# A change to a kernel

A Trainium2 kernel in raw Bass. Each change is traced through the code before it is run; then its result is given, and at the end why.

## The inputs

From the reference program:

~~~python
kernel_name = 'mk_cond_resid_d2_seqx_r2_5c0246'
~~~

The reference program's inputs, by name, type and shape:

~~~text
x: float32 [64, 128, 512]
cond_1024: float32 [64, 512]
L0_cond_W_f: float32 [512, 512]
L0_cond_b_f: float32 [512]
L0_cond_W_i: float32 [512, 512]
L0_cond_b_i: float32 [512]
L0_cond_W_h: float32 [512, 512]
L0_cond_b_h: float32 [512]
L1_cond_W_z: float32 [512, 512]
L1_cond_U_z: float32 [512, 512]
L1_cond_C_z: float32 [512, 512]
L1_cond_b_z: float32 [512]
L1_cond_W_r: float32 [512, 512]
L1_cond_U_r: float32 [512, 512]
L1_cond_C_r: float32 [512, 512]
L1_cond_b_r: float32 [512]
L1_cond_W: float32 [512, 512]
L1_cond_U: float32 [512, 512]
L1_cond_C: float32 [512, 512]
L1_cond_b: float32 [512]
~~~

## The kernel

This version passes the check below. Parts that the changes do not touch are left out, as marked.

~~~python
from contextlib import ExitStack
import concourse.bass as bass
from concourse import mybir
F32 = mybir.dt.float32
F32R = mybir.dt.float32r
F16 = mybir.dt.float16
BF16 = mybir.dt.bfloat16
I32 = mybir.dt.int32
ALU = mybir.AluOpType
ACT = mybir.ActivationFunctionType
AX = mybir.AxisListType
P = 128
KT = 4
B = 64
T = 128
NCH = 16
BC = B // NCH
TC = T // NCH
NQ = 2 * NCH
EPS = 1e-8
HS = 2.0 ** 14
EXPONENT = 0x7F800000
FLOOR = 2.0 ** -90
FLOOR1 = 2.0 ** -40
WIDE = 3
EARLY = NCH - 2
# ... lines 27 to 36 stand in the diff
    ctx = ExitStack()
    with ctx:
        def sb(name, n, dt=F32):
            return ctx.enter_context(nc.sbuf_tensor(name, [P, n], dt))
        def sem(name):
            return ctx.enter_context(nc.semaphore(name))
        x1d = nc.dram_tensor("x1_scratch", [P, KT, NCH, BC * T], F32, kind="Internal").ap()
        w_at = -(-nc.sbuf_base // 32) * 32
        W = sb("W", 3 * 2 * KT * 512, F32R)[:, :].rearrange("p (g h k n) -> p g h k n", g=3, h=2, k=KT)
        WF = W.bitcast(F32)
        xs_at = -(-nc.sbuf_base // 32) * 32
        XS = sb("XS", 2 * 2 * KT * 512, F32R)[:, :].rearrange("p (s h k n) -> p s h k n", s=2, h=2, k=KT)
        XF = XS.bitcast(F32)
        wh_at = -(-nc.sbuf_base // 32) * 32
        WH1 = sb("WH1", 3 * 2 * KT * 512, F16)[:, :].rearrange("p (g h k n) -> p g h k n", g=3, h=2, k=KT)
# ... lines 52 to 58 stand in the diff
        XH = [over(f"XH{i}", xs_at + 16384 + 8192 * i, 4096, F16).rearrange("p (h k n) -> p h k n", h=2, k=KT) for i in range(2)]
        x1c = [AR[:, 0:2048], AR[:, 2048:4096]]
        Fb = [AR[:, 4096:5120], AR[:, 5120:6144]]
        Ib = [AR[:, 6144:7168], AR[:, 7168:8192]]
        Gb = [AR[:, 8192:9216], AR[:, 9216:10240]]
        Eb = AR[:, 10240:11264]
        MK = AR[:, 11264:11776]
        W2 = over("W2", w_at, 12288, F16).rearrange("p (i h k n) -> p i h k n", i=3, h=2, k=KT)
        U = over("U", w_at + 24576, 12288, F16).rearrange("p (g h k n) -> p g h k n", g=3, h=2, k=KT)
        CW = over("CW", w_at + 24576, 6144).rearrange("p (g k n) -> p g k n", g=3, k=KT)
        XB = [a.rearrange("p (h k n) -> p h k n", h=2, k=KT) for a in (stage[1].bitcast(F16), over("XB1", xs_at + 16384, 4096, F16))]
        XP = [a.rearrange("p (g e n) -> p g e n", g=3, e=KT) for a in (over("XP0", wh_at, 6144), AR[:, 0:6144])]
        YL = AR[:, 6144:8192].rearrange("p (t e b) -> p t e b", t=TC, e=KT)
# ... lines 72 to 83 stand in the diff
        (rg, zg, hg, rf, zc, t1, *two_each) = [ST[:, i * KT * B:(i + 1) * KT * B].rearrange("p (e b) -> p e b", e=KT)
                                               for i in range(10)]
        hn, Hst = two_each[0:2], two_each[2:4]
        xbuf = [raw01[:, 2048:4096], ST[:, 0:2048], raw01[:, 0:2048]]
        HL, RL = (sb(n, 2 * KT * B, F16)[:, :].rearrange("p (e s b) -> p e s b", e=KT, s=2) for n in ("HL", "RL"))
        hhi, hlo, rhi, rlo = HL[:, :, 0], HL[:, :, 1], RL[:, :, 0], RL[:, :, 1]
        ps = [ctx.enter_context(nc.psum_tensor(f"ps{i}", [P, 512], F32)) for i in range(8)]
        W1F, W1I, W1H, UZ, UR, UH, CR, CZ, WR, WZ, CH, WH = range(12)
        staged = [*w1, *u2, c2[1], c2[0], w2[1], w2[0], c2[2], w2[2]]
# ... lines 93 to 95 left out
        X1, W1S, REST, XS0 = 6, 7, 10, 11
# ... lines 97 to 111 left out
        def by_k(a):
            return a.rearrange("p (k n) -> p k n", k=KT)
# ... lines 114 to 119 left out
        W2_ORDER = (1, 0, 2)
# ... lines 121 to 134 left out
        def scale(i):
            return slice(i, i + 1)
# ... lines 137 to 145 left out
        d_x1r = [sem(f"d_x1r_{i}") for i in range(4)]
# ... lines 147 to 150 left out
        s_w1hi, s_w1lo, s_x0hi, s_x0lo = sem("w1hi"), sem("w1lo"), sem("x0hi"), sem("x0lo")
        s_xhi, s_xlo = sem("xhi"), sem("xlo")
        s_exp, s_inv, s_up, s_dn = (sem(n) for n in ("exp", "inv", "up", "dn"))
        s_maxw, s_allw, s_maxx, s_allx, s_rest, s_restall = (sem(n) for n in ("max_w", "all_w", "max_x", "all_x", "rest", "rest_all"))
        s_maxh, s_allh, s_bound = sem("max_w1h"), sem("all_w1h"), sem("bound")
        s_w1xhi, s_w1xlo, s_dx, s_bx, s_dx1 = (sem(n) for n in ("w1x_hi", "w1x_lo", "dx", "bx", "dx1"))
        s_shi, s_slo = sem("split_hi"), sem("split_lo")
        s_mm = [sem(f"mm{g}") for g in range(3)]
        s_sig = [sem("sig_f"), sem("sig_i")]
        s_gs, s_fe, s_ni, s_lnf, s_lng = (sem(n) for n in ("gs", "fe", "ni", "ln_f", "ln_g"))
        s_scanl, s_arg, s_expl, s_exps = (sem(n) for n in ("scan_l", "arg", "exp_l", "exp_s"))
        s_s, s_scanh, s_h0, s_px, s_x1 = (sem(n) for n in ("s", "scan_h", "h0", "plus_x", "x1"))
        s_cmm, s_v = sem("c_mm"), sem("v")
        s_ehi, s_elo = sem("early_hi"), sem("early_lo")
        s_late = sem("late")
        s_lasthi, s_lastlo = sem("last_hi"), sem("last_lo")
# ... lines 167 to 172 stand in the diff
        s_zc, s_z, s_zch, s_hh, s_t1 = (sem(n) for n in ("zc_", "z", "zch", "hh", "t1_"))
        s_hhi, s_H, s_hlo, s_hn, s_y = (sem(n) for n in ("hhi", "H", "hlo", "hn_", "y"))
        def pair_order(q):
            if q == 0:
                return ((0, 0), (0, 1), (1, 0), (1, 1), (2, 0), (2, 1))
# ... lines 178 to 194 left out
        def wait_bank(e, *group):
            if place[group] >= 8:
                e.wait_ge(*emptied(place[group] - 8))
        def slot(n):
            return slice((n % 2) * 512, (n % 2 + 1) * 512)
# ... lines 200 to 229 stand in the diff
        def raw_rows(j, e, a, b):
            return raw[j % 4].rearrange("p (e n t) -> p e n t", e=KT, t=TC)[:, e, a * BC:b * BC]
        def by_step(a, n):
            return a.rearrange("p (n t) -> p t n", n=n)
        def chunks(j):
            return slice(0, CE * TC if j < 2 else 512)
        def x1_split(j, h, e):
            v, y = raw[j % 4][:, e * 512:(e + 1) * 512], XB[j % 2][:, h, e]
# ... lines 238 to 243 stand in the diff
        def late_dst(h, j, c):
            return XB[j][:, h, :, c * 32:(c + 1) * 32]
        def two(a, h):
            return a[:, 2 * h:2 * h + 2]
        block = ctx.enter_context(nc.Block())
        @block.sync
        def _(sp):
            def load_w1(i):
                g, half = W1_ORDER[i]
                sp.dma_start(half256(stage_k(g), half), half256(by_k(staged[g]), half)).then_inc(d_w1[i], 16)
            def load_stage(n):
                sp.dma_start(stage_at(n), staged[n]).then_inc(d_stage[n], 16)
            load_w1(0)
            for i, k in enumerate((0, 2)):
                sp.dma_start(xbuf[0][:, k * 512:(k + 2) * 512], x[0][:, k * 512:(k + 2) * 512]).then_inc(d_x0[i], 16)
# ... lines 259 to 272 left out
            for q in range(NQ):
# ... lines 274 to 291 left out
                if q in (2 * EARLY - 1, 2 * EARLY + 2):
                    a, b = (0, EARLY - 2) if q < 2 * EARLY else (EARLY - 2, EARLY)
                    sp.wait_ge(s_slo, 10)
                    for c in (b - 2, b - 1):
                        sp.wait_ge(d_x1d[c % 2], 16 * (c // 2 + 1))
                    load_early(0, a, b)
                if q == 2 * EARLY + 2:
                    sp.wait_ge(s_xlo, NCH - 2)
                    load_early(1, 0, EARLY)
            store_x1(NCH - 1)
            sp.wait_ge(s_px, 2)
            sp.wait_ge(d_x1d[0], 16 * (NCH // 2))
            sp.wait_ge(d_x1d[1], 16 * (NCH // 2))
            def load_x1(j):
                sp.dma_start(raw[j % 4].rearrange("p (m t) -> p m t", t=TC),
# ... lines 307 to 312 stand in the diff
                    sp.dma_start(out[j], raw[j % 4]).then_inc(d_out[j % 4], 16)
# ... lines 314 to 319 stand in the diff
                        sp.wait_ge(s_y, TC * j + tt + 1)
                        sp.dma_start(out[j].rearrange("p (t n) -> p t n", t=TC)[:, a:tt + 1],
                                     YL[:, a:tt + 1].rearrange("p t e b -> p t (e b)")).then_inc(d_last[tt], 16)
            for j in range(NCH - 5, NCH - 1):
                sp.wait_ge(d_out[j % 4], 16 * (j // 4 + 1))
            for tt in LAST:
                sp.wait_ge(d_last[tt], 16)
        @block.scalar
        def _(act):
            def w1_hi(i):
                g, half = W1_ORDER[i]
                act.wait_ge(d_w1[i], 16)
                act.activation(half256(W[:, g, 0], half), half256(stage_k(g), half), ACT.Copy).then_inc(s_w1hi, 1)
# ... lines 333 to 349 left out
            def w1x_hi(i):
                g = W1_SPLIT[i]
                act.wait_ge(s_up, scaled(W1S + g))
                act.activation(WH1[:, g, 0], stage_k(g), ACT.Copy, scale=up[:, scale(W1S + g)]).then_inc(s_w1xhi, 1)
            def magnitudes(r):
# ... lines 355 to 357 left out
                act.activation(split_place(r)[:, 0], stage_k(SPLIT[r]), ACT.Abs, accum_out=mx[:, scale(r)]).then_inc(s_maxw, 1)
            def split_hi(r, half):
                k = slice(2 * half, 2 * half + 2)
                act.wait_ge(s_up, scaled(r))
                act.activation(split_place(r)[:, 0, k], stage_k(SPLIT[r])[:, k], ACT.Copy, scale=up[:, scale(r)]).then_inc(s_shi, 1)
            def early_hi():
                act.wait_ge(d_early[0], 2 * 16 * KT)
                act.wait_ge(s_slo, 12)
                act.wait_ge(s_up, scaled(X1))
# ... lines 367 to 383 stand in the diff
                    e = n % KT
                    if n == 0:
                        act.wait_ge(d_b1, 16)
                    c = q // 2
# ... lines 388 to 390 left out
                    act.wait_ge(s_mm[0], n + 1)
                    if q >= 2:
                        act.wait_ge(s_scanl, q - 1)
                    act.activation(F[:, slot(n)], ps[bank(0, n)][:, :], ACT.Sigmoid,
                                   bias=B1[:, 0, e:e + 1], scale=back[0]).then_inc(s_sig[0], 1)
                    act.wait_ge(s_mm[1], n + 1)
# ... lines 397 to 464 left out
            for j, c in LATE:
                act.wait_ge(s_late, c - EARLY + 1)
                if j == 1:
                    act.wait_ge(s_mm[2], 4 * (NCH - 1))
                act.activation(late_dst(0, j, c), late_src(j, c), ACT.Copy, scale=up[:, scale(X1)]).then_inc(s_lasthi, 1)
            for e in range(KT):
                x1_hi(1, e)
            for t in range(T):
                j, tt = divmod(t, TC)
                u = t - 1
                if t == 0:
                    act.wait_ge(s_xpa, 12)
                    act.wait_ge(s_xpb, KT * (B_ORDER.index(0) + 1))
                    act.activation(zg, XP[0][:, 0, :, 0:B], ACT.Sigmoid).then_inc(s_z, 1)
                    act.wait_ge(s_xpb, KT * (B_ORDER.index(2) + 1))
                    for h in range(2):
                        act.activation(two(hg, h), two(XP[0][:, 2, :, 0:B], h), ACT.Tanh).then_inc(s_hh, 1)
                    act.wait_ge(s_t1, 2)
                else:
# ... lines 484 to 492 stand in the diff
                    act.wait_ge(s_H, u + 1)
# ... lines 494 to 501 stand in the diff
            def w1_lo(i):
                g, half = W1_ORDER[i]
                dve.wait_ge(s_w1hi, i + 1)
                dve.tensor_tensor(half256(W[:, g, 1], half), half256(stage_k(g), half), half256(WF[:, g, 0], half),
                                  ALU.subtract).then_inc(s_w1lo, 1)
            w1_lo(0)
            for i, k in enumerate((0, 2)):
                dve.wait_ge(s_x0hi, i + 1)
                dve.tensor_tensor(XS[:, 0, 1, k:k + 2], by_k(xbuf[0])[:, k:k + 2], XF[:, 0, 0, k:k + 2],
                                  ALU.subtract).then_inc(s_x0lo, 1)
            for i in range(1, 6):
                w1_lo(i)
            def w1h_largest():
                dve.tensor_reduce(mx[:, scale(W1S + 2)], stage_at(W1H), AX.X, ALU.max, apply_absolute_value=True).then_inc(s_maxh, 1)
# ... lines 516 to 594 left out
            def x_lo(c):
                dve.wait_ge(s_xhi, c)
                if c < WIDE:
                    dve.tensor_tensor(XS[:, c % 2, 1], by_k(xbuf[c % 3]), XF[:, c % 2, 0], ALU.subtract).then_inc(s_xlo, 1)
                else:
                    dve.scalar_tensor_tensor(out=XH[c % 2][:, 1], in0=by_k(xbuf[c % 3]), scalar=up[:, scale(XS0 + c)],
                                             in1=XH[c % 2][:, 0], op0=ALU.mult, op1=ALU.subtract).then_inc(s_xlo, 1)
            def exponent(i):
# ... lines 603 to 605 left out
                elif i == X1:
                    dve.wait_ge(s_bound, 5)
                elif i >= XS0:
                    dve.wait_ge(s_allx, i - XS0 + 1)
                else:
                    dve.wait_ge(s_allw, i - W1S + 1 if i >= W1S else i + 3)
                dve.tensor_scalar(ee[:, c].bitcast(I32), ag[:, c].bitcast(I32), EXPONENT, None, ALU.bitwise_and).then_inc(s_exp, 1)
# ... lines 613 to 623 stand in the diff
                    dve.wait_ge(s_up, n)
                    dve.tensor_scalar(bx[:, i - XS0], B1[:, 2], up[:, scale(W1S + 2)], up[:, c], ALU.mult, ALU.mult).then_inc(s_bx, 1)
# ... lines 626 to 631 stand in the diff
                dve.tensor_scalar(bound[:, 3:4], ag[:, scale(W1S + 2)], 2.0 * KT * P, 2.0, ALU.mult, ALU.add).then_inc(s_bound, 1)
                dve.wait_ge(s_restall, 1)
                dve.tensor_scalar(bound[:, 0:1], ag[:, scale(REST)], 2.0, None, ALU.mult).then_inc(s_bound, 1)
                dve.wait_ge(s_bound, 3)
                dve.tensor_tensor(bound[:, 1:2], bound[:, 2:3], bound[:, 3:4], ALU.mult).then_inc(s_bound, 1)
                dve.wait_ge(s_bound, 4)
                dve.tensor_tensor(ag[:, scale(X1)], bound[:, 1:2], bound[:, 0:1], ALU.add).then_inc(s_bound, 1)
            def w1x_lo(i):
                g = W1_SPLIT[i]
                dve.wait_ge(s_w1xhi, i + 1)
                dve.scalar_tensor_tensor(out=WH1[:, g, 1], in0=stage_k(g), scalar=up[:, scale(W1S + g)], in1=WH1[:, g, 0],
                                         op0=ALU.mult, op1=ALU.subtract).then_inc(s_w1xlo, 1)
            def split_lo(r, half):
                k = slice(2 * half, 2 * half + 2)
                dve.wait_ge(s_shi, 2 * r + half + 1)
                dve.scalar_tensor_tensor(out=split_place(r)[:, 1, k], in0=stage_k(SPLIT[r])[:, k], scalar=up[:, scale(r)],
                                         in1=split_place(r)[:, 0, k], op0=ALU.mult, op1=ALU.subtract).then_inc(s_slo, 1)
            def early_lo():
                for e in range(KT):
                    dve.wait_ge(s_ehi, e + 1)
# ... lines 652 to 662 stand in the diff
                dve.wait_ge(s_cmm, C_ORDER.index(g) + 1)
                for e in range(KT):
                    op = dve.tensor_scalar(V[:, g, e], ps[bank("v", g)][:, e * B:(e + 1) * B], B2[:, g, e:e + 1], None, ALU.add)
                    if e == KT - 1:
                        op.then_inc(s_v, 1)
# ... lines 668 to 708 left out
            def evacuate_b(n):
                g, e = B_ORDER[n // KT], n % KT
                gi = W2_ORDER.index(g)
# ... lines 712 to 723 left out
            def late_lo(i):
                j, c = LATE[i]
                dve.wait_ge(s_lasthi, i + 1)
                dve.scalar_tensor_tensor(out=late_dst(1, j, c), in0=late_src(j, c), scalar=up[:, scale(X1)],
                                         in1=late_dst(0, j, c), op0=ALU.mult, op1=ALU.subtract).then_inc(s_lastlo, 1)
# ... lines 729 to 735 left out
                evacuate_b(n)
            for e in range(3):
                x1_lo(1, e)
            for n in range(4, 8):
                evacuate_b(n)
# ... lines 741 to 788 stand in the diff
                    op.then_inc(s_high, 1)
                    dve.wait_ge(s_high, count)
                    op = dve.scalar_tensor_tensor(out=o, in0=src[:, :, B:], scalar=dn[:, scale(3 + g)], in1=o,
                                                  op0=ALU.mult, op1=ALU.add)
                op.then_inc(s_done, 1)
            for t in range(T):
                j, tt = divmod(t, TC)
                Hp, Hn = Hst[(t + 1) % 2], Hst[t % 2]
                u = t - 1
                if t == 0:
                    for h in range(2):
                        dve.wait_ge(s_hh, h + 1)
                        dve.wait_ge(s_z, 1)
                        dve.scalar_tensor_tensor(out=two(Hn, h), in0=two(hg, h), scalar=HS, in1=two(zg, h),
                                                 op0=ALU.mult, op1=ALU.mult).then_inc(s_t1, 1)
# ... lines 804 to 827 left out
                for h in range(2):
# ... lines 829 to 831 left out
                    dve.scalar_tensor_tensor(out=two(t1, h), in0=two(hg, h), scalar=HS, in1=two(zg, h),
                                             op0=ALU.mult, op1=ALU.mult).then_inc(s_t1, 1)
                if t < T - 1:
                    for h in range(2):
# ... lines 836 to 838 left out
                        dve.tensor_tensor(two(hhi, h), two(t1, h), two(zc, h), ALU.add).then_inc(s_hhi, 1)
# ... lines 840 to 843 left out
                    dve.wait_ge(s_hn, t - 1)
                dve.tensor_tensor(Hn, t1, zc, ALU.add).then_inc(s_H, 1)
                if t < T - 1:
                    dve.wait_ge(s_hhi, 2 * t + 2)
# ... lines 848 to 855 stand in the diff
                              raw[(NCH - 1) % 4].rearrange("p (e n t) -> p t e n", e=KT, t=TC)[:, TC - 1],
                              hn[(T - 1) % 2], ALU.add).then_inc(s_y, 1)
        @block.tensor
        def _(pe):
            zeros = HL.rearrange("p e s b -> p (e s b)")
            pe.wait_ge(s_hzero, 1)
            for n in range(WARM):
                pe.matmul(ps[7][:, :], zeros[:, 0:P], zeros, start=True, stop=True)
# ... lines 864 to 905 left out
            def second_weights(gi, wp, k, e):
                return W2[:, gi, wp, k, e * P:(e + 1) * P]
# ... lines 908 to 922 left out
            for i in range(12):
# ... lines 924 to 926 left out
                for n in range(12):
                    (wp, xp), k = PRODUCTS[n // KT], n % KT
                    if i == 0 and n == 0:
                        pe.wait_ge(s_lasthi, 2)
                    if i == 0 and n == 2 * KT:
                        pe.wait_ge(s_lastlo, 2)
                    op = pe.matmul(ps[bank("b", i // KT)][:, e * 64:(e + 1) * 64], second_weights(W2_ORDER.index(g), wp, k, e),
# ... lines 934 to 959 stand in the diff
                per = 2 * B if joint else B
                for kk in (0, 1):
                    if s_hi is not None:
                        pe.wait_ge(s_hi, 2 * t + kk - 1)
                    for e in range(KT):
                        for k in (2 * kk, 2 * kk + 1):
# ... lines 966 to 1015 left out
        def _(pool):
# ... lines 1017 to 1030 left out
            for q in range(2, NQ, 2):
# ... lines 1032 to 1041 left out
                if c - 1 not in DIRECT:
                    pool.wait_ge(d_add[(c - 1) % 2], 16 * ((c - 1) // 2 + 1))
                    pool.wait_ge(s_scanh, 2 * q)
                    pool.dma_start(x1c[(c - 1) % 2], HB[(c - 1) % 2], accum_op=ALU.add).then_inc(d_sum[(c - 1) % 2], 16)
            pool.wait_ge(s_slo, 10)
            pool.wait_ge(s_xlo, NCH - 2)
            for j, c in LATE:
                pool.wait_ge(s_late, c - EARLY + 1)
                pool.tensor_copy(raw[j].rearrange("p (e n) -> p e n", e=KT)[:, :, c * 32:(c + 1) * 32], late_src(j, c)).then_inc(s_lateraw, 1)
            for t in range(T):
                j, tt = divmod(t, TC)
                if t:
                    pool.wait_ge(s_zc, t)
                    pool.wait_ge(*((s_H, t - 1) if t > 1 else (s_t1, 2)))
                    pool.tensor_tensor(zc, zc, Hst[(t + 1) % 2], ALU.mult).then_inc(s_zch, 1)
                if t < T - 1:
                    if j == 0 and tt == 0:
# ... lines 1059 to 1065 stand in the diff
def kernel(**inputs):
    import numpy as np
    import concourse.bacc as bacc
    from concourse.bass_utils import run_bass_kernel_spmd as run
    a = {k: np.asarray(v) for k, v in inputs.items()}
    f32 = np.float32
    tile = lambda w: np.ascontiguousarray(w.reshape(KT, P, 512).transpose(1, 0, 2).reshape(P, KT * 512))
    bias = lambda *b: np.ascontiguousarray(np.stack([v.reshape(KT, P) for v in b]).transpose(2, 0, 1))
# ... lines 1074 to 1093 left out
    last = y[-1].reshape(P, TC, KT, B).transpose(3, 1, 2, 0).reshape(B, TC, KT * P)
    return np.concatenate([first, last], axis=1)
~~~

## The check

Each version is built for the chip and then run in the instruction-level simulator with its race detector on. The run must end, and the outputs must be finite and agree with the reference within bounds. A version can fail by a data race, a semaphore race, a deadlock, NaN or inf, wrong values, a read of memory that it has not written, or a refusal by the build. The simulator fills memory that was never written with NaN and refuses most reads of bytes that still belong to an earlier tile.

## Change 1, to the kernel above

~~~diff
--- before.py
+++ after.py
@@ -27,10 +27,11 @@
 LOOK = 4
 LAST_LOOK = 9
 PARTS = TC // 2
-FILL = 18
 WARM = 14
-JOINT = T - 2 * TC
-RESET = 1
+JOINT = 2 * TC
+QUICK = 4
+TURNS = 7
+SUMS = (6, 8, 17)
 LAST = (3, 6, 7)
 PRODUCTS = ((0, 0), (1, 0), (0, 1))
 def build(nc, x, cond, w1, b1, w2, u2, c2, b2, out):
@@ -52,7 +53,7 @@
         def over(name, offset, n, dt=F32):
             return nc.alloc_sbuf_tensor_at(name, [P, n], dt, offset=offset)[:, :]
         raw01 = sb("raw01", 2 * 2048)
-        AR = sb("AR", 16640)
+        AR = sb("AR", 16768)
         stage = [AR[:, 12288:14336], AR[:, 14336:16384]]
         raw = [stage[0], raw01[:, 0:2048], raw01[:, 2048:4096], over("raw3", xs_at + 8192, 2048)]
         HB = [over("HB0", xs_at, 2048), over("HB1", xs_at + 8192, 2048)]
@@ -72,12 +73,20 @@
         Lb = sb("Lb", 8 * 129)[:, :]
         Ls = Lb.rearrange("p (s t) -> p s t", t=129)
         LT = AR[:, 11776:12288].rearrange("p (c j r t) -> p c j r t", c=2, j=2, t=TC)
+        SW = [a.rearrange("p (h k n) -> p h k n", h=2, k=KT)
+              for a in (over("SW0", xs_at, 4096, F16), AR[:, 8192:10240].bitcast(F16), AR[:, 10240:12288].bitcast(F16))]
+        sw_from = [AR[:, 6144:8192], over("SWfrom", xs_at + 24576, 2048), AR[:, 6144:8192]]
+        XT = [a.rearrange("p (h m k n) -> p h m k n", h=2, m=3, k=2)
+              for a in (over("XT0", xs_at + 24576, 3072, F16), AR[:, 6144:7680].bitcast(F16))]
+        Y1, Y2 = over("Y1", xs_at + 24576 + 6144, 512), AR[:, 7680:8192]
+        TA, TB = (Lb[:, i * 512:(i + 1) * 512].rearrange("p (k n) -> p k n", k=2) for i in range(2))
+        DV = AR[:, 16384:16768].rearrange("p (g e b) -> p g e b", g=3, e=2)
         CT = sb("CT", KT * B)[:, :].rearrange("p (k b) -> p k b", k=KT)
         B1 = sb("B1", 12)[:, :].rearrange("p (g e) -> p g e", g=3)
         B2 = sb("B2", 12)[:, :].rearrange("p (g e) -> p g e", g=3)
         V = sb("V", 12 * B)[:, :].rearrange("p (g e b) -> p g e b", g=3, e=KT)
         mx, ag, ee, er, up, dn = (sb(n, 11 + NCH) for n in ("mx", "ag", "ee", "er", "up", "dn"))
-        dx1, bound = sb("dx1", 3), sb("bound", 4)
+        dx1, ux1, bound = sb("dx1", 3), sb("ux1", 3), sb("bound", 4)
         dx = sb("dx", 3 * NCH)[:, :].rearrange("p (c g) -> p c g", g=3)
         bx = sb("bx", KT * NCH)[:, :].rearrange("p (c e) -> p c e", e=KT)
         ST = sb("ST", 10 * KT * B)
@@ -167,6 +176,9 @@
         s_pa, s_xpa, s_pb, s_xpb = sem("prj_a"), sem("xp_a"), sem("prj_b"), sem("xp_b")
         s_x1hi, s_x1lo = sem("x1hi"), sem("x1lo")
         s_prj, s_xp = sem("prj"), sem("xp")
+        d_sw, s_sws, s_swhi, s_swlo = [sem(f"d_sw_{i}") for i in range(3)], sem("sw_sums"), sem("sw_hi"), sem("sw_lo")
+        s_xs, s_ux1, s_dv = sem("x1_sums"), sem("ux1"), sem("dv")
+        s_xa, s_prev, s_predv = sem("xp_by_act"), sem("v_in_bank"), sem("dv_in_bank")
         s_R, s_Z, s_C = sem("R"), sem("Z"), sem("C")
         s_rh, s_pr, s_zh, s_pz, s_ch, s_pc = (sem(n) for n in ("r_high", "prer_", "z_high", "prez_", "c_high", "preh_"))
         s_r, s_rhi, s_rf, s_rlo = (sem(n) for n in ("r", "rhi", "rf_", "rlo"))
@@ -200,30 +212,64 @@
         def segments(n):
             return range(4 * (n % 2), 4 * (n % 2) + 4)
         R, C, Z, PB = (0, 1), (2, 3), 4, (5, 6, 7)
-        def fills(j, part=None):
-            return [(j, part, g, e, n % KT, *PRODUCTS[n // KT], n) for g in W2_ORDER for e in range(KT) for n in range(3 * KT)]
+        def by_seven(j):
+            return QUICK <= j < NCH - 1
+        turns = []
+        for j in range(1, NCH - 1):
+            turns += [(j, g, m) for g in W2_ORDER for m in range(TURNS if by_seven(j) else KT)]
+        turns += [(NCH - 1, g, part) for part in range(PARTS) for g in W2_ORDER]
+        def turn(j, g, m):
+            return turns.index((j, g, m))
+        def products_of(i):
+            return 3 * KT * (KT if turns[i][0] == NCH - 1 else 1)
+        def of_seven(i, *ms):
+            return 0 <= i < len(turns) and by_seven(turns[i][0]) and turns[i][2] in ms
+        def turns_of(j):
+            return [i for i in range(len(turns)) if turns[i][0] == j]
+        def by_act(i):
+            return of_seven(i, 0, 4)
+        xp_count, xa_count = [], []
+        for i in range(len(turns)):
+            xp_count.append((xp_count[-1] if i else 0) + (0 if by_act(i) else 2 if turns[i][0] == NCH - 1 else 1))
+            xa_count.append((xa_count[-1] if i else 0) + by_act(i))
+        def preloads(i, m):
+            return sum(of_seven(n, m) for n in range(i + 1))
+        def bank_ready(i):
+            if of_seven(i, 1):
+                return s_prev, preloads(i, 1)
+            if of_seven(i, 3):
+                return s_predv, preloads(i, 3)
+            return (s_xa, xa_count[i - 3]) if by_act(i - 3) else (s_xp, xp_count[i - 3])
         def fills_of_step(t):
             j, tt = divmod(t, TC)
             if j < NCH - 2:
-                return fills(j + 1)[FILL * tt:FILL * (tt + 1)]
-            todo = [item for part in range(PARTS) for item in fills(NCH - 1, part)]
+                todo = [(i, n) for i in turns_of(j + 1) for n in range(products_of(i))]
+                return todo[len(todo) * tt // TC:len(todo) * (tt + 1) // TC]
+            todo = [(i, n) for i in turns_of(NCH - 1) for n in range(products_of(i))]
             i, n = t - TC * (NCH - 2), 2 * TC - 2
             return todo[len(todo) * i // n:len(todo) * (i + 1) // n] if i < n else []
         def look(t):
-            return LOOK if t < TC * (NCH - 2) else LAST_LOOK
-        def number(j, part, g, e):
-            if part is None:
-                return 12 * (j - 1) + KT * W2_ORDER.index(g) + e
-            return 12 * (NCH - 2) + 3 * part + W2_ORDER.index(g)
-        def xp_after(i):
-            return i + 1 + max(0, i + 1 - 12 * (NCH - 2))
+            j = t // TC
+            return LAST_LOOK if j >= NCH - 2 else 2 * LOOK if by_seven(j + 1) else LOOK
+        def complete(items):
+            return [i for i, n in items if n == products_of(i) - 1]
+        def done_first(t):
+            return complete(fills_of_step(t)[:look(t)]) if t >= 0 else []
+        def done_second(t):
+            return complete(fills_of_step(t)[look(t):]) if t >= 0 else []
         def xp_ready(t, g):
             j, tt = divmod(t, TC)
             if j < NCH - 1:
-                return xp_after(number(j, None, g, KT - 1))
-            return xp_after(number(j, tt // 2, g, KT - 1)) - (1 - tt % 2)
+                return xp_count[turn(j, g, TURNS - 1 if by_seven(j) else KT - 1)]
+            return xp_count[turn(j, g, tt // 2)] - (1 - tt % 2)
+        def halves_of(j):
+            return sum(TURNS if by_seven(c) else KT for c in range(1, j + 1))
+        BLOCKS = (1, 0, 3, 4, 5, 2, 6)
+        SUM_ORDER = (3, 0, 6, 2)
+        def summed(j, m):
+            return 4 * (j - QUICK) + SUM_ORDER.index(m) + 1
         def is_joint(t, g):
-            return t < JOINT and g != RESET
+            return t < JOINT and g == 0
         CE = EARLY * BC
         def x1_rows(j, e, a, b):
             return x1d[:, e, a:b].rearrange("p c (b j t) -> p (c b) j t", j=NCH, t=TC)[:, :, j]
@@ -238,6 +284,20 @@
             if j < NCH - 1:
                 return v[:, chunks(j)], y[:, chunks(j)]
             return by_step(v, B), y.rearrange("p (t n) -> p t n", t=TC)
+        def blocks_of(j, m):
+            y, z = XB[j % 2].rearrange("p h k (u n) -> p h k u n", u=2), XT[j % 2]
+            return {0: (TB, z[:, :, 0]), 1: (x1_block(j, 0, 0), y[:, :, 0:2, 0]), 2: (TB, y[:, :, 0:2, 1]), 3: (TA, z[:, :, 1]),
+                    4: (x1_block(j, 1, 0), y[:, :, 2:4, 0]), 5: (x1_block(j, 1, 1), y[:, :, 2:4, 1]), 6: (TA, z[:, :, 2])}[m]
+        def x1_block(j, kk, half):
+            return raw[j % 4].rearrange("p (k n t) -> p k n t", k=KT, t=TC)[:, 2 * kk:2 * kk + 2, :, 4 * half:4 * half + 4]
+        def by_4(a):
+            return a.rearrange("p (n t) -> p n t", t=TC // 2)
+        def by_k4(a):
+            return a.rearrange("p k (n t) -> p k n t", t=TC // 2)
+        def by_e(a):
+            return a.rearrange("p (e n) -> p e n", e=2)
+        def xp_block(j, g, ee, half):
+            return XP[j % 2][:, g, 2 * ee:2 * ee + 2].rearrange("p e (u n) -> p e u n", u=2)[:, :, half]
         LATE = [(j, c) for j in range(2) for c in (EARLY, EARLY + 1)]
         def late_src(j, c):
             return LT[:, c % 2, j].rearrange("p (e b) t -> p e (b t)", e=KT)
@@ -307,6 +367,11 @@
                              x1d.rearrange("p e c (b j t) -> p (e c b) j t", j=NCH, t=TC)[:, :, j]).then_inc(d_x1r[j % 4], 16)
             load_x1(2)
             load_x1(3)
+            def load_sw(i):
+                sp.dma_start(sw_from[i], staged[(WR, WZ, WH)[i]]).then_inc(d_sw[i], 16)
+            load_sw(0)
+            sp.wait_ge(s_mm[2], 4 * NCH)
+            load_sw(1)
             for j in range(NCH):
                 if j < NCH - 1:
                     sp.wait_ge(s_y, TC * (j + 1))
@@ -314,6 +379,9 @@
                     if j + 4 < NCH:
                         sp.wait_ge(d_out[j % 4], 16 * (j // 4 + 1))
                         load_x1(j + 4)
+                    if j == 0:
+                        sp.wait_ge(s_swlo, KT)
+                        load_sw(2)
                 else:
                     for i, tt in enumerate(LAST):
                         a = LAST[i - 1] + 1 if i else 0
@@ -367,17 +435,55 @@
                 for e in range(KT):
                     v, high = x1_split(0, 0, e)
                     act.activation(high, v, ACT.Copy, scale=up[:, scale(X1)]).then_inc(s_ehi, 1)
-            def x1_hi(j, e):
-                if e == 0:
+            def x1_hi(j, i):
+                if i == 0:
                     act.wait_ge(*((d_x1r[j % 4], 16 * ((j + 2) // 4)) if j > 1 else (d_early[1], 16 * KT)))
                     if j == 1:
                         act.wait_ge(s_mm[2], 4 * (NCH - 1))
                     elif j == 2:
                         act.wait_ge(s_pb, 3)
                     else:
-                        act.wait_ge(s_prj, 12 * (j - 2))
-                v, high = x1_split(j, 0, e)
+                        act.wait_ge(s_prj, turns_of(j - 2)[-1] + 1)
+                if by_seven(j):
+                    m = BLOCKS[i]
+                    if m in SUM_ORDER:
+                        act.wait_ge(s_xs, summed(j, m))
+                    v, halves = blocks_of(j, m)
+                    if m in SUM_ORDER:
+                        act.activation(halves[:, 0], v, ACT.Copy, scale=up[:, scale(X1)]).then_inc(s_x1hi, 1)
+                        return
+                    for k in range(2):
+                        op = act.activation(by_4(halves[:, 0, k]), v[:, k], ACT.Copy, scale=up[:, scale(X1)])
+                    op.then_inc(s_x1hi, 1)
+                    return
+                v, high = x1_split(j, 0, i)
                 act.activation(high, v, ACT.Copy, scale=up[:, scale(X1)]).then_inc(s_x1hi, 1)
+            def sw_hi(i, k):
+                act.wait_ge(s_sws, 4 * (i + 1))
+                act.activation(SW[i][:, 0, k], by_k(sw_from[i])[:, k], ACT.Copy, scale=up[:, scale(i)]).then_inc(s_swhi, 1)
+            def put(i, v, done):
+                g = turns[i][1]
+                gi = W2_ORDER.index(g)
+                act.activation(by_4(ps[PB[i % 3]][:, :]),
+                               v.rearrange("p e b -> p (e b)").unsqueeze(2).to_broadcast([P, 2 * B, TC // 2]), ACT.Copy, scale=ux1[:, gi:gi + 1]).then_inc(done, 1)
+            def put_v(i):
+                act.wait_ge(s_ux1, 1)
+                act.wait_ge(s_xp, xp_count[i - 3])
+                put(i, V[:, turns[i][1], 0:2], s_prev)
+            def take(i):
+                j, g, m = turns[i]
+                gi = W2_ORDER.index(g)
+                act.wait_ge(s_prj, i + 1)
+                if m == 4:
+                    act.activation(xp_block(j, g, 0, 0), by_e(ps[PB[i % 3]][:, :]), ACT.Copy, scale=dx1[:, gi:gi + 1]).then_inc(s_xa, 1)
+                    return
+                if of_seven(i - 1, 6):
+                    act.wait_ge(s_xp, xp_count[i - 1])
+                act.wait_ge(s_dv, 1)
+                act.wait_ge(s_dx1, 1)
+                act.activation(Y1, ps[PB[i % 3]][:, :], ACT.Copy, scale=dx1[:, gi:gi + 1]).then_inc(s_xa, 1)
+                act.wait_ge(s_xa, xa_count[i])
+                put(i + 3, DV[:, g], s_predv)
             def sigmoids(q):
                 F, I = Fb[q % 2], Ib[q % 2]
                 for n in (2 * q, 2 * q + 1):
@@ -484,9 +590,18 @@
                     for h in range(2):
                         act.wait_ge(s_pr, 2 * u + h + 1)
                         act.activation(two(rg, h), two(rg, h), ACT.Sigmoid).then_inc(s_r, 1)
+                    for i in done_second(t - 1):
+                        if of_seven(i + 3, 1):
+                            put_v(i + 3)
+                    for i in done_first(t):
+                        if by_act(i):
+                            take(i)
                     act.wait_ge(s_pz, u + 1)
                     act.activation(zc, zg, ACT.Sigmoid, scale=-1.0).then_inc(s_zc, 1)
                     act.activation(zg, zg, ACT.Sigmoid).then_inc(s_z, 1)
+                    for i in done_first(t):
+                        if of_seven(i + 3, 1):
+                            put_v(i + 3)
                     for h in range(2):
                         act.wait_ge(s_pc, 2 * u + h + 1)
                         act.activation(two(hg, h), two(hg, h), ACT.Tanh).then_inc(s_hh, 1)
@@ -494,8 +609,17 @@
                 if t >= 2:
                     act.wait_ge(s_y, t - 1)
                 act.activation(hn[t % 2], Hst[t % 2], ACT.Copy, scale=1.0 / HS).then_inc(s_hn, 1)
-                if 2 <= tt < 6 and j + 2 < NCH:
+                for i in done_second(t):
+                    if by_act(i):
+                        take(i)
+                if by_seven(j + 2):
+                    if tt < TURNS:
+                        x1_hi(j + 2, tt)
+                elif 2 <= tt < 6 and j + 2 < NCH:
                     x1_hi(j + 2, tt - 2)
+                for i in range(3):
+                    if 2 <= t - SUMS[i] < 2 + KT:
+                        sw_hi(i, t - SUMS[i] - 2)
         @block.vector
         def _(dve):
             dve.memset(HL, 0.0).then_inc(s_hzero, 1)
@@ -613,11 +737,12 @@
                 dve.tensor_scalar(er[:, c].bitcast(I32), ag[:, c].bitcast(I32), EXPONENT, EXPONENT,
                                   ALU.bitwise_and, ALU.bitwise_xor).then_inc(s_inv, 1)
                 dve.wait_ge(s_exp, n)
-                f = 2.0 ** -14 / (HS if 3 <= i < 6 else 1)
-                least = FLOOR1 if i >= W1S else FLOOR
+                room = 4.0 if i < 3 or i == X1 else 1.0
+                f = room * 2.0 ** -14 / (HS if 3 <= i < 6 else 1)
+                least = FLOOR if 3 <= i < 6 else FLOOR1
                 dve.tensor_scalar(dn[:, c], ee[:, c], least, f, ALU.max, ALU.mult).then_inc(s_dn, 1)
                 dve.wait_ge(s_inv, n)
-                dve.tensor_scalar(up[:, c], er[:, c], 2.0 / least, 2.0 ** 13, ALU.min, ALU.mult).then_inc(s_up, 1)
+                dve.tensor_scalar(up[:, c], er[:, c], 2.0 / least, 2.0 ** 13 / room, ALU.min, ALU.mult).then_inc(s_up, 1)
                 if i >= XS0:
                     dve.wait_ge(s_dn, n)
                     dve.tensor_scalar(dx[:, i - XS0], dn[:, W1S:W1S + 3], dn[:, c], None, ALU.mult).then_inc(s_dx, 1)
@@ -626,6 +751,8 @@
                 if i == X1:
                     dve.wait_ge(s_dn, n)
                     dve.tensor_scalar(dx1[:, :], dn[:, 0:3], dn[:, c], None, ALU.mult).then_inc(s_dx1, 1)
+                    dve.wait_ge(s_up, n)
+                    dve.tensor_scalar(ux1[:, :], up[:, 0:3], up[:, c], None, ALU.mult).then_inc(s_ux1, 1)
             def x1_bound():
                 dve.wait_ge(s_allx, NCH)
                 dve.tensor_reduce(bound[:, 2:3], ag[:, XS0:XS0 + NCH], AX.X, ALU.max).then_inc(s_bound, 1)
@@ -652,11 +779,50 @@
                     (v, high), (_, low) = x1_split(0, 0, e), x1_split(0, 1, e)
                     dve.scalar_tensor_tensor(out=low, in0=v, scalar=up[:, scale(X1)], in1=high,
                                              op0=ALU.mult, op1=ALU.subtract).then_inc(s_elo, 1)
-            def x1_lo(j, e):
-                dve.wait_ge(s_x1hi, KT * (j - 1) + e + 1)
-                (v, high), (_, low) = x1_split(j, 0, e), x1_split(j, 1, e)
+            def x1_lo(j, i):
+                dve.wait_ge(s_x1hi, halves_of(j - 1) + i + 1)
+                if by_seven(j):
+                    v, halves = blocks_of(j, BLOCKS[i])
+                    high, low = halves[:, 0], halves[:, 1]
+                    if BLOCKS[i] not in SUM_ORDER:
+                        for k in range(2):
+                            op = dve.scalar_tensor_tensor(out=by_4(low[:, k]), in0=v[:, k], scalar=up[:, scale(X1)],
+                                                          in1=by_4(high[:, k]), op0=ALU.mult, op1=ALU.subtract)
+                        op.then_inc(s_x1lo, 1)
+                        return
+                else:
+                    (v, high), (_, low) = x1_split(j, 0, i), x1_split(j, 1, i)
                 dve.scalar_tensor_tensor(out=low, in0=v, scalar=up[:, scale(X1)], in1=high,
                                          op0=ALU.mult, op1=ALU.subtract).then_inc(s_x1lo, 1)
+            def x1_sum(j, m):
+                n = summed(j, m)
+                if m == 3:
+                    dve.wait_ge(d_x1r[j % 4], 16 * ((j + 2) // 4))
+                else:
+                    dve.wait_ge(s_xs, n - 1)
+                o, a, b, op = {3: (TA, x1_block(j, 1, 1), x1_block(j, 0, 1), ALU.subtract),
+                               0: (TB, by_k4(TA), x1_block(j, 0, 0), ALU.add),
+                               6: (TA, x1_block(j, 1, 0), by_k4(TB), ALU.subtract),
+                               2: (TB, x1_block(j, 0, 1), x1_block(j, 0, 0), ALU.subtract)}[m]
+                for k in range(2):
+                    last = dve.tensor_tensor(by_4(o[:, k]), a[:, k], b[:, k], op)
+                last.then_inc(s_xs, 1)
+            def sw_sums(i, part):
+                a11, a21, a12, a22 = (by_k(sw_from[i])[:, 2 * k:2 * k + 2, 256 * e:256 * e + 256] for k in range(2) for e in range(2))
+                if part == 0:
+                    dve.wait_ge(d_sw[i], 16)
+                    dve.tensor_tensor(a22, a21, a22, ALU.add).then_inc(s_sws, 1)
+                    dve.wait_ge(s_sws, 4 * i + 1)
+                    dve.tensor_tensor(a21, a11, a21, ALU.subtract).then_inc(s_sws, 1)
+                else:
+                    dve.wait_ge(s_sws, 4 * i + 2)
+                    dve.tensor_tensor(a11, a22, a11, ALU.subtract).then_inc(s_sws, 1)
+                    dve.wait_ge(s_sws, 4 * i + 3)
+                    dve.tensor_tensor(a12, a12, a11, ALU.subtract).then_inc(s_sws, 1)
+            def sw_lo(i, k):
+                dve.wait_ge(s_swhi, KT * i + k + 1)
+                dve.scalar_tensor_tensor(out=SW[i][:, 1, k], in0=by_k(sw_from[i])[:, k], scalar=up[:, scale(i)],
+                                         in1=SW[i][:, 0, k], op0=ALU.mult, op1=ALU.subtract).then_inc(s_swlo, 1)
             def add_b2(g):
                 if g == C_ORDER[0]:
                     dve.wait_ge(d_b2, 16)
@@ -741,48 +907,64 @@
             x1_lo(1, 3)
             for n in range(8, 12):
                 evacuate_b(n)
-            def evacuate(j, part, g, e, step=None):
-                i = number(j, part, g, e)
+            def evacuate(i, step=None):
+                j, g, m = turns[i]
                 if i == 0:
                     dve.wait_ge(d_x1d[0], 16 * (NCH // 2))
                     dve.wait_ge(d_x1d[1], 16 * (NCH // 2))
                     dve.wait_ge(s_lasthi, 4)
                 dve.wait_ge(s_prj, i + 1)
                 gi = W2_ORDER.index(g)
-                if part is None:
-                    out = XP[j % 2][:, g, e].rearrange("p (t n) -> p t n", t=TC)
-                    src, v = by_step(ps[PB[i % 3]][:, :], B), V[:, g, e].unsqueeze(1).to_broadcast([P, TC, B])
+                p = ps[PB[i % 3]][:, :]
+                if j == NCH - 1:
+                    out = XP[j % 2][:, g, :, (2 * m + step) * B:(2 * m + step + 1) * B]
+                    src, v = p.rearrange("p (e t n) -> p t e n", e=KT, t=2)[:, step], V[:, g]
+                elif not by_seven(j):
+                    out = XP[j % 2][:, g, m].rearrange("p (t n) -> p t n", t=TC)
+                    src, v = by_step(p, B), V[:, g, m].unsqueeze(1).to_broadcast([P, TC, B])
+                elif m == 1:
+                    dve.wait_ge(s_xa, xa_count[i])
+                    out, src, v = Y1, p, Y1
+                elif m == 2:
+                    dve.wait_ge(s_xp, xp_count[i] - 1)
+                    out, src, v = Y2, p, Y1
                 else:
-                    out = XP[j % 2][:, g, :, (2 * part + step) * B:(2 * part + step + 1) * B]
-                    src, v = ps[PB[i % 3]][:, :].rearrange("p (e t n) -> p t e n", e=KT, t=2)[:, step], V[:, g]
+                    dve.wait_ge(s_xp, xp_count[turn(j, g, 2)])
+                    out = xp_block(j, g, int(m != 5), int(m != 6))
+                    src, v = by_e(p), by_e(Y2 if m == 3 else Y1)
                 dve.scalar_tensor_tensor(out=out, in0=src, scalar=dx1[:, gi:gi + 1], in1=v,
                                          op0=ALU.mult, op1=ALU.add).then_inc(s_xp, 1)
-            def complete(items):
-                return [(j, part, g, e) for j, part, g, e, k, wp, xp, n in items if n == 11 and (part is None or e == KT - 1)]
+            def in_parts(i):
+                return turns[i][0] == NCH - 1
             def evacuate_first(t):
-                late = complete(fills_of_step(t - 1)[look(t - 1):]) if t else []
-                for j, part, g, e in [b for b in late if b[1] is not None] + complete(fills_of_step(t)[:look(t)]):
-                    evacuate(j, part, g, e, 0)
+                for i in [n for n in done_second(t - 1) if in_parts(n)] + done_first(t):
+                    if not by_act(i):
+                        evacuate(i, 0)
             def evacuate_second(t):
-                late = complete(fills_of_step(t - 1)[look(t - 1):]) if t else []
-                for j, part, g, e in late + complete(fills_of_step(t)[:look(t)]):
-                    if part is not None:
-                        evacuate(j, part, g, e, 1)
-                for j, part, g, e in complete(fills_of_step(t)[look(t):]):
-                    if part is None:
-                        evacuate(j, part, g, e)
+                for i in done_second(t - 1) + done_first(t):
+                    if in_parts(i):
+                        evacuate(i, 1)
+                for i in done_second(t):
+                    if not in_parts(i) and not by_act(i):
+                        evacuate(i)
             def add_x(t, dst, b, g, es, s_high, s_done, count):
                 j, tt = divmod(t, TC)
                 joint = is_joint(t, g)
                 w = 2 * B if joint else B
                 src = ps[b][:, 0:len(es) * w].rearrange("p (e b) -> p e b", e=len(es))
-                xx = XP[j % 2][:, g, es[0]:es[-1] + 1, tt * B:(tt + 1) * B]
+                xx = XP[j % 2][:, g, es[0]:es[-1] + 1]
+                if by_seven(j):
+                    xx = xx.rearrange("p e (u n t) -> p e u n t", u=2, t=TC // 2)[:, :, tt // 4, :, tt % 4]
+                else:
+                    xx = xx[:, :, tt * B:(tt + 1) * B]
                 o = dst[:, es[0]:es[-1] + 1]
                 if j == 0:
                     dve.wait_ge(s_xpa, KT * (W2_ORDER.index(g) + 1))
                     dve.wait_ge(s_xpb, KT * (B_ORDER.index(g) + 1))
                 else:
                     dve.wait_ge(s_xp, xp_ready(t, g))
+                    if by_seven(j):
+                        dve.wait_ge(s_xa, xa_count[turn(j, g, 4)])
                 op = dve.scalar_tensor_tensor(out=o, in0=src[:, :, 0:B], scalar=dn[:, scale(3 + g)], in1=xx,
                                               op0=ALU.mult, op1=ALU.add)
                 if joint:
@@ -848,8 +1030,20 @@
                     dve.wait_ge(s_H, u + 1)
                     dve.tensor_tensor(hlo, Hn, hhi, ALU.subtract).then_inc(s_hlo, 1)
                 evacuate_second(t)
-                if 3 <= tt < 7 and j + 2 < NCH:
+                if by_seven(j + 2):
+                    if tt:
+                        x1_lo(j + 2, tt - 1)
+                    for m in {0: (3, 0), 3: (6,), 4: (2,)}.get(tt, ()):
+                        x1_sum(j + 2, m)
+                elif 3 <= tt < 7 and j + 2 < NCH:
                     x1_lo(j + 2, tt - 3)
+                if t == 2:
+                    dve.tensor_tensor(DV, V[:, :, 2:4], V[:, :, 0:2], ALU.subtract).then_inc(s_dv, 1)
+                for i in range(3):
+                    if 0 <= t - SUMS[i] < 2:
+                        sw_sums(i, t - SUMS[i])
+                    if 3 <= t - SUMS[i] < 3 + KT:
+                        sw_lo(i, t - SUMS[i] - 3)
             dve.wait_ge(s_hn, T)
             dve.wait_ge(s_y, T - 1)
             dve.tensor_tensor(YL[:, TC - 1],
@@ -934,26 +1128,54 @@
                                    XB[0][:, xp, k, CE * TC:], start=n == 0, stop=n == 11)
                 if e == KT - 1:
                     op.then_inc(s_pb, 1)
-            def project(j, part, g, e, k, wp, xp, n):
-                i = number(j, part, g, e)
-                if n == 0 and (part is None or e == 0):
+            def ready(j, g, m, i, n):
+                if g != W2_ORDER[0]:
+                    return
+                if by_seven(j):
+                    count = halves_of(j - 1) + BLOCKS.index(m) + 1
+                elif m == 0:
+                    count = halves_of(j)
+                else:
+                    return
+                if n == 0:
+                    pe.wait_ge(s_x1hi, count)
+                    if j == 1:
+                        pe.wait_ge(s_lasthi, 4)
+                if n == 2 * KT:
+                    pe.wait_ge(s_x1lo, count)
+                    if j == 1:
+                        pe.wait_ge(s_lastlo, 4)
+            def seven(i, n):
+                j, g, m = turns[i]
+                gi = W2_ORDER.index(g)
+                (wp, xp), e, k = PRODUCTS[n // 4], n % 4 // 2, n % 2
+                if n == 0 and m == 0 and j == QUICK:
+                    pe.wait_ge(s_swlo, KT * (gi + 1))
+                w = SW[gi] if m in (0, 2, 3, 5) else W2[:, gi]
+                kk, ee = {0: (0, 0), 1: (0, 0), 2: (1, 1), 3: (0, 1), 4: (1, 0), 5: (1, 0), 6: (1, 1)}[m]
+                ee = 2 * ee + e
+                op = pe.matmul(ps[PB[i % 3]][:, e * 256:(e + 1) * 256], w[:, wp, 2 * kk + k, ee * P:(ee + 1) * P],
+                               blocks_of(j, m)[1][:, xp, k], start=n == 0 and m in (0, 2), stop=n == 11, skip_group_check=True)
+                if n == 11:
+                    op.then_inc(s_prj, 1)
+            def project(i, n):
+                j, g, m = turns[i]
+                if n == 0:
                     if i < 3:
                         pe.wait_ge(*emptied(max(m for m in range(len(groups)) if m % 8 == PB[i])))
                     else:
-                        pe.wait_ge(s_xp, xp_after(i - 3))
-                    if g == W2_ORDER[0] and e == 0 and not part:
-                        pe.wait_ge(s_x1hi, KT * j)
-                        if j == 1:
-                            pe.wait_ge(s_lasthi, 4)
-                if n == 2 * KT and g == W2_ORDER[0] and e == 0 and not part:
-                    pe.wait_ge(s_x1lo, KT * j)
-                    if j == 1:
-                        pe.wait_ge(s_lastlo, 4)
+                        pe.wait_ge(*bank_ready(i))
+                ready(j, g, m, i, n)
+                if by_seven(j):
+                    seven(i, n)
+                    return
+                e = n // 12 if j == NCH - 1 else m
+                (wp, xp), k = PRODUCTS[n % 12 // KT], n % KT
                 x, o = XB[j % 2][:, xp, k], ps[PB[i % 3]][:, :]
-                if part is not None:
-                    x, o = x[:, 2 * part * B:(2 * part + 2) * B], o[:, e * 2 * B:(e + 1) * 2 * B]
-                op = pe.matmul(o, second_weights(W2_ORDER.index(g), wp, k, e), x, start=n == 0, stop=n == 11)
-                if n == 11 and (part is None or e == KT - 1):
+                if j == NCH - 1:
+                    x, o = x[:, 2 * m * B:(2 * m + 2) * B], o[:, e * 2 * B:(e + 1) * 2 * B]
+                op = pe.matmul(o, second_weights(W2_ORDER.index(g), wp, k, e), x, start=n % 12 == 0, stop=n % 12 == 11)
+                if n == products_of(i) - 1:
                     op.then_inc(s_prj, 1)
             def recurrent_first(t, banks, g, S, s_hi):
                 joint = is_joint(t, g)
@@ -1059,7 +1281,7 @@
                         pool.wait_ge(s_elo, KT)
                         pool.wait_ge(s_lateraw, len(LATE))
                     if j >= 1 and tt == 0:
-                        pool.wait_ge(s_x1lo, KT * j)
+                        pool.wait_ge(s_x1lo, halves_of(j))
                     pool.wait_ge(s_hn, t + 1)
                     v = raw[j % 4].rearrange("p (e n t) -> p t e n", e=KT, t=TC)[:, tt]
                     pool.tensor_tensor(v if j < NCH - 1 else YL[:, tt], v, hn[t % 2], ALU.add).then_inc(s_y, 1)
~~~

### Trace

1. Hunks in order.
 - Constants: `FILL`, `RESET` go; `JOINT = 2 * TC`, `QUICK = 4`, `TURNS = 7`, `SUMS = (6, 8, 17)` arrive.
 - `AR` grows by 128 floats.
 - New views `SW`, `sw_from`, `XT`, `Y1`, `Y2`, `TA`, `TB`, `DV`; new tensor `ux1`.
 - New semaphores `d_sw`, `s_sws`, `s_swhi`, `s_swlo`, `s_xs`, `s_ux1`, `s_dv`, `s_xa`, `s_prev`, `s_predv`.
 - The turn tables replace `fills`/`number`; `blocks_of` and helpers follow.
 - Sync: `load_sw(0..2)`.
 - Scalar: `x1_hi` by blocks, `sw_hi`, `put`, `take`, and step-loop calls.
 - Vector: `room` in the exponents, `ux1`, `x1_lo`, `x1_sum`, `sw_sums`, `sw_lo`, evacuations, `add_x` layout.
 - Tensor: `ready`, `seven`, `project` over banks `PB`.
 - Pool: the wait becomes `halves_of(j)`.

2. Placement. `XS` holds 2*2*4*512*4 = 32768 bytes from `xs_at`. `SW0` takes 0..8192, `raw3` 8192..16384, `XB1` 16384..24576, `XT0` 24576..30720, `Y1` 30720..32768. The last two share bytes with `SWfrom`. In `AR`, `sw_from[0]` and `sw_from[2]` are the same floats 6144:8192, later `XT1` plus `Y2`. `DV` is 16384:16768, exactly the growth (3*2*64 = 384, ending at 16768). All fit; the shared ranges need ordering, taken below.

3. Is the `XT0`/`SWfrom` reuse ordered? `sw_lo(1, 3)` runs at t = 8+6 = 14. The first `XT0` write is `x1_hi(4, 1)`, block m=0, after `act.wait_ge(s_xs, summed(j, m))`. That count comes from Vector sums in step 16, later on its in-order queue, and the intervening `s_xs` waits follow that work. Order holds.

4. Does PSUM accumulation start correctly in `seven`? `start=n == 0 and m in (0, 2)`. For m=0, n=0 writes columns 0:256 and clears the bits of the whole bank; n=2 writes 256:512 with the bits clear, so it overwrites. The Trainium skill's PSUM page says a `first_mm` clears the entire 2 KiB bank. For m=1 ScalarE preloads V; the bits remain set from turn i-3, which covered all 512 columns, so the matmul adds. m=4, 5, 6 continue banks of m=1, 2, 3. `bank_ready` waits for the preload or for the reader of turn i-3. No fault appears.

5. The weight sums, by hand. `sw_sums(i, part)` runs at t = 6,7 / 8,9 / 17,18, and `s_sws` counts 4, 8, 12 in that order. `sw_hi(i, k)` runs at t - SUMS[i] = 2..5:
 - t=8 (0,0); t=9 (0,1); t=10 (0,2),(1,0); t=11 (0,3),(1,1); t=12 (1,2); t=13 (1,3).
 So `s_swhi` is 1 after (0,0), 3 after (0,2), 4 after (1,0), 5 after (0,3), 6 after (1,1).

6. The two sets interleave, while `dve.wait_ge(s_swhi, KT * i + k + 1)` assumes they do not. Does Vector read an unwritten high half? Its `sw_lo` order is t=9 (0,0), t=10 (0,1), t=11 (0,2) then (1,0), t=12 (0,3),(1,1), t=13 (1,2), t=14 (1,3). (0,3) asks for 4, which (1,0) of ScalarE meets. But Vector has already passed the wait of its own (1,0), for 5, and 5 is ScalarE's (0,3). (1,1) asks 6, met exactly. The high halves are therefore ready. Is it a deadlock that Vector at t=11 waits for ScalarE's (0,3) of t=11? ScalarE reaches it after `s_H` of that step, which Vector has posted earlier, so it proceeds.

7. The same interleaving hits `s_swlo`. Counts after each Vector `sw_lo`: (0,0) 1, (0,1) 2, (0,2) 3, (1,0) 4, (0,3) 5. The consumer on Sync is:
 `if j == 0: sp.wait_ge(s_swlo, KT); load_sw(2)`
 KT is 4. The value 4 is reached by (1,0) in step 11, not by (0,3) in step 12. The wait is plainly meant as "set 0 is finished", yet set 0 still has one read to make.

8. What does that read touch? `sw_lo(0, 3)` takes `in0=by_k(sw_from[0])[:, k]` with k=3, floats 1536:2048 of the view, so `AR` 7680:8192. `load_sw(2)` runs `sp.dma_start(sw_from[2], staged[...WH...])`, and `sw_from[2]` is `AR[:, 6144:8192]`, which includes those bytes.

9. Can another Sync wait order them? In trip j=0 Sync waits `s_y` for TC*(0+1) = 8, sends out[0], waits `d_out[0]` for 16, issues `load_x1(4)`, then waits `s_swlo` for 4. `s_y` = 8 comes from step 7. The next wait, `s_y` for 16, comes after `load_sw(2)`. Nothing requires the fifth `s_swlo` increment. On the Vector side, (0,3) waits only on `s_swhi`; no wait there involves `d_sw[2]` until `sw_sums(2, 0)` at t=17. So the DMA write and the Vector read are unordered. If the DMA lands first, the low half of r's fourth slice would be formed from h weights against the old high half.

10. Is ScalarE's `sw_hi(0, 3)` read also exposed? It is not: Vector (1,0) waited for 5 before posting the fourth `s_swlo`, so that read precedes the DMA. The exposed access is only Vector's (0,3).

11. Remaining places, briefly. `pe.wait_ge(s_swlo, KT * (gi + 1))` has the same miscount, but `seven` first runs at step 24, behind `s_x1hi` counts posted after step 14. `Y2` and `XT1` reuse `sw_from[2]` after `sw_lo(2, 3)` at t=23; they follow behind the waits on `s_xp` and `s_xs`. `SW[2]` overlaps `LT`, and ScalarE's `s_y` waits put pool's late copies before t=19. `put`'s broadcast reads and `add_x`'s view keep to a few dims and legal engines. The space growth is small.

12. Weighing. The one fault found is the wait value on `s_swlo`: a DMA write to `AR` 7680:8192 unordered with the read of `sw_lo(0, 3)`. The missing order is the same on every run; wrong values would only follow in some timings. The race detector should report a data race first.

Verdict before the run: it fails with a data race (chance of passing: 6 in 100).

### Result

The version failed with a data race.

~~~text
RaceCondition: Single-core race (core 0)
READ(AR) without proper synchronization with prior op WRITE(AR) that updates d_sw_2 to 16, but this READ only waited on d_sw_2 >= 0. The prior op is SDMA packets on HWDGE queue of SP (qSPDynamicHW) engines 0,1,2,3,4,5,6,7,8,9,10,11,12,13,14,15 (#69 on engine 0).
Prior Instruction I-198 :  SP DMACopy wait:S[sw_lo]>=4 out=[dt.float32@AR_set+6144:[[16768, 128], [1, 2048]]] in=[dt.float32@in_w2h_set:[[2048, 128], [1, 2048]]] queue=qSPDynamicHW mode=Copy oob_is_err=True cce_op=AluOpType.bypass single_packet=False ant_dge_precooked=True  update:S[d_sw_2]+=16
Current Instruction I-6114 : DVE TensorScalarPtr wait:S[sw_hi]>=4 out=[dt.float16@SW0_59_set+3584:[[4096, 128], [1, 512]]] in=[dt.float32@AR_set+7680:[[16768, 128], [1, 512]], dt.float32@up_set:[[27, 128], [1, 1]], dt.float16@SW0_59_set+1536:[[4096, 128], [1, 512]]] op0=AluOpType.mult reverse0=False op1=AluOpType.subtract reverse1=False apply_transpose=False is_tensor_scalar_addr=False is_scalar_tensor_tensor=True is_tensor_tensor_scan=False negate_second_output=False  update:S[sw_lo]++1
~~~

## Trying a fix

Steps 7 to 9 found it: I-198, after sw_lo>=4, writes AR 6144:8192, while I-6114, sw_lo(0, 3), reads from 7680. Every set-wise count needs contiguous sets, Tensor's `KT * (gi + 1)` included; starting set 1 one step later in SUMS supplies that everywhere.

~~~diff
--- before.py
+++ after.py
@@ -32,5 +32,5 @@
 QUICK = 4
 TURNS = 7
-SUMS = (6, 8, 17)
+SUMS = (6, 9, 17)
 LAST = (3, 6, 7)
 PRODUCTS = ((0, 0), (1, 0), (0, 1))
~~~

ScalarE splits set 0 at steps 8 to 11 and set 1 at 11 to 14; Vector's low halves run at 9 to 12, then 12 to 15. Within a shared step set 0 comes first, so four now means set 0 finished. Set 1 still ends before the sums of step 16 release XT0, and no new wait closes a cycle. The main risk is a later fault that this race hid, in the bank preloads or the shared Y1 and Y2. Chance of passing: 82 in 100.

The patched version failed with a data race.

~~~text
RaceCondition: Single-core race (core 0)
WRITE(Lb) without proper synchronization with prior op READ(Lb) which is DVE instruction #1128, but this WRITE is only synchronized with DVE instructions through #1124.
Prior Instruction I-6439 : DVE TensorScalarPtr wait:S[x1hi]>=15 out=[dt.float16@XT0_61_set+2048:[[3072, 128], [1, 512]]] in=[dt.float32@Lb_set:[[1032, 128], [1, 512]], dt.float32@up_set+6:[[27, 128], [1, 1]], dt.float16@XT0_61_set+512:[[3072, 128], [1, 512]]] op0=AluOpType.mult reverse0=False op1=AluOpType.subtract reverse1=False apply_transpose=False is_tensor_scalar_addr=False is_scalar_tensor_tensor=True is_tensor_tensor_scan=False negate_second_output=False  update:S[x1lo]++1
[cut]
~~~

### A second try, on top of the first

The message no longer names AR or d_sw_2: the first fault is gone, and one it hid shows. Prior I-6439, DVE #1128, reads Lb from 0, which is `TA`, into the low half at XT0+2048. Its wait for 15 is halves_of(3) = 12 plus 3, so it is `x1_lo(4, 2)`, block 3, at step 19. The current instruction is cut; right after, `x1_sum(4, 6)` writes `TA` over, so it is likely that one. It waits only for s_xs 2, posted in step 16, and synchronization reaches only #1124. Change 1's block table set this off. A repair can make that sum wait for block 3's low half on s_x1lo. The other sums follow later Vector posts: block 2's through s_xs, a new chunk's through s_hhi.

~~~diff
--- before.py
+++ after.py
@@ -801,4 +801,6 @@
                 else:
                     dve.wait_ge(s_xs, n - 1)
+                if m == 6:
+                    dve.wait_ge(s_x1lo, halves_of(j - 1) + BLOCKS.index(3) + 1)
                 o, a, b, op = {3: (TA, x1_block(j, 1, 1), x1_block(j, 0, 1), ALU.subtract),
                                0: (TB, by_k4(TA), x1_block(j, 0, 0), ALU.add),
~~~

For chunk 4 the new wait asks s_x1lo for 15, the post of the very read that the message names, and each later chunk asks for the matching count. Vector has issued that instruction already, so no deadlock arises. Y1 and Y2 reuse waits on s_xp or s_xa, which covers earlier reads. What remains is code after step 19 that has not yet run: bank preloads, the block layout of XP and the accuracy of the seven products. Chance of passing: 77 in 100.

The patched version passed the check.

Both reported races are gone and the version passes; it was not run on a chip. The retiming restores contiguous sets and gives up one step of overlap between sets 0 and 1. The added wait holds `x1_sum(j, 6)` until block 3's low half is complete. The line of the writing instruction is cut from the second message; that the writer is this sum is read from the code, and the passing run bears it out, since its only new wait stands in that sum. The Tensor wait for `KT * (gi + 1)` now counts whole sets too, which no run tested alone. The first forecast looked to the bank preloads, `Y1` and `Y2`; the second race lay in `Lb`.

## Why change 1 failed

Two rules decide it. First, a count does not name its producer: a wait for four increments stands for "set 0 is finished" only if no other set posts before set 0's last. Before the change there were no such sets, and Sync reloaded nothing here. A chip is exposed too: Sync does not wait for the fifth post of `s_swlo`, which is the one that this read makes, and the read does not wait on `d_sw[2]`, so nothing orders the reload and the read either way. If the DMA lands first, part of set 0's low half is built from h's weights (not run).

Second, the race detector does not take Vector's issue order as order between a read and a later write of the same bytes; it wants a wait that covers the read, or an explicit drain between them. Before the change `x1_lo` read its source from `raw` alone, and no Vector sum rewrote a scratch view that it reads. `TA` has two uses per chunk, and the wait on `s_xs` in the second orders it behind earlier sums, not behind the split of the first. No run shows what a chip does with that pair.

The trace in hindsight. The verdict was right, and steps 5 to 9 decided it. Step 2 is false where it calls the 384 floats of `DV` "exactly the growth": `AR` grows by 128, from 16640 to 16768, so `DV` also takes 16384:16640, which `AR` already had, and the trace did not ask what else uses them.

Step 10's point about `sw_hi(0, 3)` agrees with the reported read being Vector's.

Step 12 names a single fault. A second stood behind it: the trace listed `TA` and `TB` as new views and never examined their reuse, where `x1_sum(4, 6)` rewrites `TA` in the step in which `x1_lo(4, 2)` reads it.

To carry over. When one counting semaphore serves several sets of work and a schedule constant lets their steps overlap, list the increments in issue order and check which one actually meets a wait meant for "set finished" before a buffer is reloaded. Do the same for each scratch view that is written twice: find the wait that covers its last reader, on the same engine too.
